# A change to a kernel

A Trainium2 kernel in raw Bass. Each change is traced through the code before it is run; then its result is given, and at the end why.

## The inputs

From the reference program:

~~~python
kernel_name = 'mk_perceiver_d2_seqx_r8_8d0760'
~~~

The reference program's inputs, by name, type and shape:

~~~text
x: float32 [32, 64, 256]
ctx_512: float32 [32, 1601, 64]
L0_xattn_Wq: float32 [256, 256]
L0_xattn_Wkv_expand: float32 [512, 64]
L0_xattn_Wout: float32 [256, 256]
L0_attn_Wq: float32 [256, 256]
L0_attn_bq: float32 [256]
L0_attn_Wk: float32 [256, 256]
L0_attn_bk: float32 [256]
L0_attn_Wv: float32 [256, 256]
L0_attn_bv: float32 [256]
L0_attn_Wo: float32 [256, 256]
L0_attn_bo: float32 [256]
L0_ffn_w1: float32 [1024, 256]
L0_ffn_w2: float32 [256, 1024]
L1_xattn_Wq: float32 [2048, 256]
L1_xattn_w_kc_q: float32 [16, 128, 192]
L1_xattn_w_kc_kv: float32 [16, 128, 64]
L1_xattn_W_qr: float32 [16, 192, 64]
L1_xattn_W_kr: float32 [16, 64, 64]
L1_xattn_Wo: float32 [256, 2048]
L1_attn_Wq: float32 [256, 256]
L1_attn_Wk: float32 [256, 256]
L1_attn_Wv: float32 [256, 256]
L1_attn_Wo: float32 [256, 256]
L1_ffn_gate_w: float32 [16, 256]
L1_ffn_sgate_w: float32 [1, 256]
L1_ffn_w13: float32 [16, 352, 256]
L1_ffn_w2: float32 [16, 256, 176]
L1_ffn_shared_gate_up_w: float32 [1408, 256]
L1_ffn_shared_down_w: float32 [256, 704]
~~~

## The kernel

This version passes the check below. Parts that the changes do not touch are left out, as marked.

~~~python
import math
from contextlib import ExitStack
import numpy as np
import concourse.bass as bass
from concourse import mybir
F32 = mybir.dt.float32
F32R = mybir.dt.float32r
BF16 = mybir.dt.bfloat16
ALU = mybir.AluOpType
ACT = mybir.ActivationFunctionType
AX = mybir.AxisListType
P = 128
B, S, D = 32, 64, 256
NT = B * S // P
# ... lines 15 to 20 left out
SK = 1601
DCX = 64
# ... lines 23 to 26 left out
class Steps:
    def __init__(self, engine, sem):
        self.engine, self.sem, self.base, self.n = engine, sem, 0, 0
    def start(self, base):
        self.base, self.n = base, 0
# ... lines 32 to 35 left out
    def done(self, instruction):
        instruction.then_inc(self.sem, 1)
        self.n += 1
        self.engine.wait_ge(self.sem, self.base + self.n)
# ... lines 40 to 53 left out
def small_attention(nc, sb, pb, sem, kind, name, w, x_all, const, nth, steps_before):
    ident, identb, maskb, head4, onesbd = (const[k] for k in ("ident", "identb", "maskb", "head4", "onesbd"))
    G = range(SLOTS)
    before = nth * NT
# ... lines 58 to 74 left out
    if kind == "context":
        ctxT = [sb(f"{name}_ctxT{g}", [DCX, P]) for g in G]
# ... lines 77 to 86 left out
    s_ctx = sem("attention_ctx_tile")
# ... lines 88 to 103 left out
    s_x = sem("attention_x_updated")
# ... lines 105 to 111 left out
    def is_first(r):
        return isinstance(r, int) and r == 0
    with nc.Block() as block:
        @block.gpsimd
        def _(pool):
# ... lines 117 to 120 left out
            with pool.Fori(0, ROUNDS) as r:
                for g in G:
                    if kind == "context":
                        pool.wait_ge(s_qk, LEAD + r * SLOTS)
                        pool.wait_ge(s_v, LEAD + r * SLOTS)
                        pool.tensor_copy(ctxT[g][:, :], w["ctx"][:, bass.ds((r * SLOTS + g) * P, P)])\
                            .then_inc(s_ctx, 1)
# ... lines 128 to 131 left out
                if kind == "bias":
                    for g in G:
                        x = x_all[:, bass.ds(r * SLOTS + g, 1), :]
                        pool.wait_ge(s_xn, r * SLOTS + before + g + 1)
                        pool.tensor_tensor(x, x, added[:, :].unsqueeze(1), ALU.add).then_inc(s_xb, 1)
        @block.tensor
        def _(pe):
# ... lines 139 to 141 left out
            def turn_x(r, g):
                pe.wait_ge(s_xn, r * SLOTS + before + g + 1)
                for c in range(DC):
                    last = pe.transpose(front[g][:, c * P:(c + 1) * P], xn[g][:, c * P:(c + 1) * P], ident[:, :])
                last.then_inc(s_xT, 1)
            def project(r, g):
                pe.wait_ge(s_xTc, r * SLOTS + before + g + 1)
                if kind == "context":
                    pe.wait_ge(s_ctx, r * SLOTS + before + g + 1)
# ... lines 151 to 182 left out
            def scores(r, g):
                pe.wait_ge(s_x, LEAD + r * SLOTS + before)
                pe.wait_ge(s_qTc, r * SLOTS + before + g + 1)
                pe.wait_ge(s_kbd, r * SLOTS + before + g + 1)
                for u in range(2):
                    pe.matmul(score[g][:, u, :], identb[:, :], maskb[:, :].unsqueeze(1).broadcast_to([P, 8, S]),
                              start=True, stop=False, skip_group_check=True)
                for c in range(DC):
                    for u in range(2):
                        rows = slice(S * u, S * u + S)
                        for b in range(2):
                            last = pe.matmul(score[g][S * b:S * b + S, u, c * D:(c + 1) * D],
                                             qT[g][rows, c, b * S:(b + 1) * S], kbd[g][rows, c, :, b * S:(b + 1) * S],
                                             start=False, stop=(c == DC - 1), skip_group_check=True)
                last.then_inc(s_sc, 1)
# ... lines 198 to 232 left out
        def _(act):
            def keep_xT(r, g):
                act.wait_ge(s_xT, r * SLOTS + before + g + 1)
                act.copy(xnT[g][:, :, :], front[g][:, 0:D]).then_inc(s_xTc, 1)
            def keep_qk(r, g):
                if kind == "context":
                    act.wait_ge(s_qk, LEAD + r * SLOTS + before + g + 1)
                    act.copy(qk[g][:, :], front[g][:, :]).then_inc(s_qkc, 1)
            def keep_v(r, g):
# ... lines 242 to 248 left out
                act.copy(vbd[g][S:P, :, :, DH:2 * DH], v[S:P, :, :, :]).then_inc(s_vc, 1)
            def keep_qkT(r, g):
                act.wait_ge(s_qT, r * SLOTS + before + g + 1)
                act.copy(qT[g][:, :, :], front[g][:, 0:D]).then_inc(s_qTc, 1)
# ... lines 253 to 260 left out
            def keep_probT(r, g):
                act.wait_ge(s_pT, r * SLOTS + before + g + 1)
                act.copy(probT[g][:, 0:4, :], score[g][:, 0, :])
                act.copy(probT[g][:, 4:8, :], score[g][:, 1, :]).then_inc(s_pTc, 1)
# ... lines 265 to 267 left out
        def _(dve):
            step = Steps(dve, s_dve)
            if nth == 0:
                dve.sem_inc(s_x, LEAD)
            if kind == "bias":
                dve.wait_ge(s_bo, 1)
                dve.tensor_tensor(added[:, :], front[0][:, 0:D], w["bo"][:, :], ALU.add).then_inc(s_boc, 1)
            def normalise(r, slot):
                if slot:
                    return
                x = [x_all[:, bass.ds(r * SLOTS + g, 1), :] for g in G]
                step.each(lambda g: dve.bn_stats(stats[g][:, :], x[g]))
                dve.memset(mv[0][:, 2:3], 0.0)
                step.each(lambda g: dve.bn_aggr(mv[g][:, 0:2], stats[g][:, :]))
                for g in G:
                    dve.tensor_scalar(mv[g][:, 1:2], mv[g][:, 1:2], EPS, None, ALU.add).then_inc(s_var, 1)
                for g in G:
                    dve.wait_ge(s_rstd, r * SLOTS + before + g + 1)
                    dve.tensor_scalar(xn[g][:, :], x[g], mv[g][:, 0:1], rstd[g][:, 0:1], ALU.subtract, ALU.mult)\
                        .then_inc(s_xn, 1)
            def keep_qk(r, g):
# ... lines 289 to 291 left out
                if kind == "bias":
                    dve.tensor_tensor(qk[g][:, :], front[g][:, :], w["bqk"][:, :], ALU.add).then_inc(s_qkc, 1)
                else:
# ... lines 295 to 297 left out
                    dve.tensor_tensor(t1[g][:, :], front[g][:, :], w["cos"][:, :], ALU.mult)
                    dve.tensor_tensor(t2p[:, :, 0], fp[:, :, 1], sn[:, :, 0], ALU.mult)
                    step.done(dve.tensor_tensor(t2p[:, :, 1], fp[:, :, 0], sn[:, :, 1], ALU.mult))
                    dve.tensor_tensor(qk[g][:, :], t1[g][:, :], t2[g][:, :], ALU.add).then_inc(s_qkc, 1)
            def shift(r, g):
# ... lines 303 to 305 left out
                dve.tensor_tensor(prob[g][:, :, :], sc, rmax[g][:, :].unsqueeze(2).broadcast_to([P, H, S]),
                                  ALU.subtract).then_inc(s_shift, 1)
            def scale_heads(r, g):
                dve.wait_ge(s_o, r * SLOTS + before + g + 1)
                step.done(dve.reciprocal(rden[g][:, :], score[g][:, 0, D:2 * D]))
                dve.tensor_tensor(headsT[g][:, :, :], score[g][:, 0, 0:D].rearrange("p (c t) -> p c t", c=DC),
                                  rden[g][:, :].rearrange("p (c t) -> p c t", c=DC), ALU.mult).then_inc(s_on, 1)
            def update_x(r, g):
# ... lines 314 to 317 left out
                dve.tensor_tensor(x, score[g][:, 1, 0:D].unsqueeze(1), x, ALU.add).then_inc(s_x, 1)
# ... lines 319 to 321 left out
            rounds(dve, (normalise, keep_qk),
                   ((normalise, 1), (shift, 0), (keep_qk, 1), (scale_heads, 0), (update_x, 0)), start)
    return steps_before + ROUNDS * dve_steps
CH, CK, CQ = 16, 128, 192
HALF = CQ // 2
CP = CH // 2
# ... lines 328 to 336 stand in the diff
    kept = (sb("cx_wbig", [P, DC, CP, 2 * CQ]), sb("cx_mw", [P, CP, 2, 3, DCX]), sb("cx_wvo", [P, CP, D]))
    shapes = {"wq": [P, CH, D], "wkcq": [P, CH, CQ], "wqrT": [DCX, CH, 2, CQ], "wkrT": [DCX, CH, DCX],
              "wkckv": [P, CH, DCX], "woT": [P, CH, D]}
    raw = {key: prep_sb(f"cx_{key}", shape) for key, shape in shapes.items()}
    return kept, raw, [(raw[key][tuple(slice(None) for _ in shape)], a[f"cx_{key}"])
                       for key, shape in shapes.items()]
def absorb_weights(nc, sem, raw, wbig, mw, wvo):
    wq, wkcq, wqrT, wkrT, wkckv, woT = (raw[key] for key in ("wq", "wkcq", "wqrT", "wkrT", "wkckv", "woT"))
    with ExitStack() as prep:
# ... lines 346 to 355 left out
        def rotated(pe, o, j):
            for cs in range(2):
                for e, tile, rows, cols in ((0, 0, slice(0, P), slice(0, P)), (0, 1, slice(0, 64), slice(P, CQ)),
                                            (1, 1, slice(64, P), slice(P, CQ)), (1, 2, slice(0, P), slice(0, P))):
                    at = (cs * 3 + tile) * DCX
# ... lines 361 to 371 left out
        with nc.Block() as block:
# ... lines 373 to 384 left out
            @block.scalar
            def _(act):
                for n, (_, _, kept, w) in enumerate(jobs):
                    if n % 2 == 1:
                        act.wait_ge(s_made, n + 1)
                        act.copy(kept, bank[n % 8][:, 0:w]).then_inc(s_act, 1)
# ... lines 391 to 401 stand in the diff
    q1 = [sb(f"cx_q1{i}", [P, 2, CP, S], F32R) for i in range(2)]
    q2 = [sb(f"cx_q2{i}", [P, 2, CP, S], F32R) for i in range(2)]
    qs = sb("cx_qs", [DCX, 2, CP, S])
    stats = sb("cx_stats", [P, 6])
    mv = sb("cx_mv", [P, 3])
    rstd = sb("cx_rstd", [P, 1])
# ... lines 408 to 417 left out
    nmh = sb("cx_nmh", [P, PIECES // 2], BF16)
    nml = sb("cx_nml", [P, PIECES // 2], BF16)
    rden = sb("cx_rden", [P, QW])
    summed = sb("cx_summed", [P, CP, S])
    heads = sb("cx_heads", [P, CP, 2, S])
    mx = [pb(f"cx_mx{i}", [P, 2, 512]) for i in range(2)]
# ... lines 424 to 440 stand in the diff
    s_xn = sem("cx_normalised")
    s_xT = sem("cx_x_turned")
    s_xTc = sem("cx_xT_kept")
    s_big = sem("cx_big_queries")
    s_rot = sem("cx_queries_rotated")
    s_eff = sem("cx_queries_made")
# ... lines 447 to 455 left out
    s_st = sem("cx_scores")
    s_exp = sem("cx_exp")
    s_av = sem("cx_values_added")
# ... lines 459 to 461 left out
    s_avk = sem("cx_summed_kept")
    s_hd = sem("cx_heads_scaled")
    s_out = sem("cx_out")
    s_x = sem("cx_x_updated")
    s_dve = sem("cx_dve_step")
    def nk(kt):
# ... lines 468 to 478 stand in the diff
        return kt % RING if kt < NKT - 1 else RING
    def batches(engine, before, batch):
        before()
        batch(0, 0, 0, True, True)
        with engine.Fori(0, NT - 2) as t:
            batch(2 * t + 1, t, 1, True, True)
            batch(2 * t + 2, t + 1, 0, True, True)
        batch(B - 3, NT - 2, 1, True, True)
        batch(B - 2, NT - 1, 0, False, True)
        batch(B - 1, NT - 1, 1, False, False)
    def is_first(n):
        return isinstance(n, int) and n == 0
    with nc.Block() as block:
# ... lines 492 to 511 stand in the diff
            def add(n, kt):
                rows = slice(0, nk(kt))
                pool.wait_ge(s_exp, n * 2 * NKT + 2 * kt + 1)
                if kt == 1:
                    pool.wait_ge(s_sum, n)
# ... lines 517 to 521 left out
            def before():
                for i in range(2):
                    pool.memset(k2[i][DCX:P, :].bitcast(F32), 0.0).then_inc(s_set, 1)
                    pool.memset(q2[i][DCX:P, :, :, :].bitcast(F32), 0.0).then_inc(s_set, 1)
                pool.wait_ge(s_set, 4)
                for i in range(2):
# ... lines 528 to 556 stand in the diff
                if not is_first(t):
                    pe.wait_ge(s_mr, 2 * t * PIECES)
                for c in range(DC):
                    last = pe.transpose(mx[0][:, 0, c * P:(c + 1) * P], xn[:, c * P:(c + 1) * P], ident[:, :])
                last.then_inc(s_xT, 1)
            def big(t, j):
                if j == 0:
                    pe.wait_ge(s_xTc, t + 1)
                if j >= 2:
                    pe.wait_ge(s_rot, t * CP + j - 1)
# ... lines 567 to 572 left out
            def effective(t, j):
                pe.wait_ge(s_rot, t * CP + j + 1)
                at = (j % 4) * P
# ... lines 576 to 584 left out
            def queries(t, j):
                if 2 <= j < CP + 2:
                    effective(t, j - 2)
                if j < CP:
                    big(t, j)
# ... lines 590 to 597 stand in the diff
                    else:
                        pe.wait_ge(s_q1b, t + 1)
                        pe.wait_ge(s_q2b, t + 1)
                if not (is_first(n) and i < 2):
                    pe.wait_ge(s_mr, n * PIECES + max(i - 1, 0))
# ... lines 603 to 614 stand in the diff
                    for part, (w, lo) in enumerate(((nmh, True), (nml, False))):
# ... lines 616 to 635 stand in the diff
                    last = pe.matmul(av[DCX * p:DCX * p + DCX, :], kv[e][0:nk(kt), kt, :],
                                     prob[slot(kt)][0:nk(kt), p, :], start=(kt == 0), stop=(kt == NKT - 1))
                last.then_inc(s_av, 1)
            def denominators(n):
                for p in range(2):
                    pe.wait_ge(s_acc[p], (n + 1) * NSUM)
                pe.wait_ge(s_rowk, min(2 * n + 4, 2 * B) if isinstance(n, int) else 2 * n + 4)
# ... lines 643 to 645 left out
            def out(t):
                pe.wait_ge(s_hd, 2 * t + 2)
                for j in range(CP):
                    last = pe.matmul(misc[:, 0:D], heads[:, j, :, :], wvo[:, j, :],
                                     start=(j == 0), stop=(j == CP - 1))
                last.then_inc(s_out, 1)
# ... lines 652 to 717 stand in the diff
            def keep_queries(t, g):
                act.wait_ge(s_eff, t * CP + 4 * g + 4)
                if g == 0 and not is_first(t):
                    act.wait_ge(s_st, (2 * t - 1) * 2 * NKT)
                    act.wait_ge(s_q2b, t)
                for e in range(2):
                    q = mx[g][DCX * e:DCX * e + DCX, 1, :].rearrange("p (j b s) -> p j b s", b=2, s=S)
                    for up in range(2):
                        act.copy(q1[0][DCX * up:DCX * up + DCX, e, 4 * g:4 * g + 4, :], q[:, :, 0, :])
                    last = act.copy(qs[:, e, 4 * g:4 * g + 4, :], q[:, :, 1, :])
                last.then_inc(s_q1a, 1)
            def odd_queries(t):
                if not is_first(t):
                    act.wait_ge(s_st, 2 * t * 2 * NKT)
# ... lines 732 to 734 left out
            def exps(n, kt):
                rows = slice(0, nk(kt))
                for p in range(2):
                    act.wait_ge(s_st, n * 2 * NKT + 2 * kt + p + 1)
                    if p == 0 and not (is_first(n) and (kt < RING or kt == NKT - 1)):
# ... lines 740 to 745 left out
                        act.wait_ge(s_av, use * NKT + m + 1)
# ... lines 747 to 749 left out
            def keep_rows(n, e, p):
                act.wait_ge(s_row, 2 * n + p + 1)
                act.copy(q2[e][DCX:DCX + 1, p, :, :], misc[0:1, :]).then_inc(s_rowk, 1)
            def keep_summed(n):
                act.wait_ge(s_av, (n + 1) * NKT)
                if not is_first(n):
                    act.wait_ge(s_hd, n)
# ... lines 757 to 769 stand in the diff
                for kt in range(NKT):
# ... lines 771 to 788 stand in the diff
            keep_summed(B - 1)
# ... lines 790 to 808 stand in the diff
                step.done(dve.bn_stats(stats[:, :], x))
                dve.memset(mv[:, 2:3], 0.0)
                step.done(dve.bn_aggr(mv[:, 0:2], stats[:, :]))
                dve.tensor_scalar(mv[:, 1:2], mv[:, 1:2], EPS, None, ALU.add).then_inc(s_var, 1)
                dve.wait_ge(s_rstd, t + 1)
                if not is_first(t):
                    dve.wait_ge(s_xT, t)
                dve.tensor_scalar(xn[:, :], x, mv[:, 0:1], rstd[:, 0:1], ALU.subtract, ALU.mult).then_inc(s_xn, 1)
            def rotate(t, j):
                dve.wait_ge(s_big, t * CP + j + 1)
                if j >= 2:
                    dve.wait_ge(s_eff, t * CP + j - 1)
                q = mx[j % 2][:, 0, 0:3 * P].rearrange("p (m b s) -> p m b s", b=2, s=S)
                for cs in range(2):
                    last = dve.tensor_tensor(turn[j % 2][:, cs, :, :, :], q,
                                             tab[:, cs, :, :].unsqueeze(2).broadcast_to([P, 3, 2, S]), ALU.mult)
                last.then_inc(s_rot, 1)
            def split(t, g):
                dve.wait_ge(s_q1a, 2 * t + g + 1)
                for e in range(2):
                    q = mx[g][DCX * e:DCX * e + DCX, 1, :].rearrange("p (j b s) -> p j b s", b=2, s=S)
                    last = dve.tensor_tensor(q2[0][0:DCX, e, 4 * g:4 * g + 4, :], q[:, :, 0, :],
                                             q1[0][0:DCX, e, 4 * g:4 * g + 4, :].bitcast(F32), ALU.subtract)
                last.then_inc(s_q2a, 1)
            def odd_queries(t):
                dve.wait_ge(s_q1b, t + 1)
                dve.tensor_tensor(q2[1][0:DCX, :, :, :], qs[:, :, :, :], q1[1][0:DCX, :, :, :].bitcast(F32),
                                  ALU.subtract).then_inc(s_q2b, 1)
# ... lines 837 to 840 left out
            def negate_max(n, base):
                step.start(base)
                dve.wait_ge(s_mr, (n + 1) * PIECES)
                step.done(dve.tensor_reduce(nmax[:, :], mhalf[:, :, :], AX.X, ALU.max, negate=True))
                step.done(dve.tensor_copy(nmh[:, :], nmax[:, :]))
                dve.tensor_tensor(nml[:, :], nmax[:, :], nmh[:, :], ALU.subtract).then_inc(s_nm, 1)
            def add(n, kt):
                rows = slice(0, nk(kt))
                dve.wait_ge(s_exp, n * 2 * NKT + 2 * kt + 2)
# ... lines 850 to 856 left out
            def invert(n, half):
                dve.wait_ge(s_sum, n + 1)
                cols = slice(half * QW // 2, (half + 1) * QW // 2)
                dve.reciprocal(rden[:, cols], misc[:, cols]).then_inc(s_rcp, 1)
            def scale_heads(n, e):
                dve.wait_ge(s_rcp, 2 * n + 2)
                dve.wait_ge(s_avk, n + 1)
                dve.tensor_tensor(heads[:, :, e, :], summed[:, :, :], rden[:, :].rearrange("p (j s) -> p j s", s=S),
                                  ALU.mult).then_inc(s_hd, 1)
            def update_x(t):
                dve.wait_ge(s_out, t + 1)
                x = x_all[:, bass.ds(t, 1), :]
                dve.tensor_tensor(x, misc[:, 0:D].unsqueeze(1), x, ALU.add).then_inc(s_x, 1)
            def before():
# ... lines 871 to 918 stand in the diff
            scale_heads(B - 1, 1)
            update_x(NT - 1)
def context_layout(inp, a, rows, spread):
    f = np.float32
    a["cx_wq"] = inp["L1_xattn_Wq"].reshape(CH, CK, D).transpose(1, 0, 2)
    odd = np.concatenate([np.arange(P, CQ), np.arange(P)])
# ... lines 925 to 931 left out
    def angles(n, dim):
        inv = f(1.0) / f(10000.0) ** (np.arange(0, dim, 2, dtype=f) / f(dim))
        g = np.arange(n, dtype=f)[:, None] * inv[None, :].astype(f)
        return np.repeat(np.cos(g), 2, axis=1).astype(f), np.repeat(np.sin(g), 2, axis=1).astype(f)
    cos, sin = angles(S, CQ)
    sin = np.roll(sin, HALF, axis=1) * np.where(np.arange(CQ) < HALF, 1.0, -1.0).astype(f)
    tab = np.stack([cos.T, sin.T], axis=0)
    lo, hi = tab[:, 0:P], tab[:, P:CQ]
# ... lines 940 to 950 stand in the diff
    for g in range(SLOTS):
        dve.tensor_scalar(back[g], amax[g], 1.0 / 127.0, None, ALU.mult)
    step.each(lambda g: dve.reciprocal(inv[g], amax[g]))
    step.each(lambda g: dve.tensor_scalar(inv[g], inv[g], 127.0, None, ALU.mult))
    step.each(lambda g: dve.tensor_scalar(tmp[g], rows[g], inv[g], ROUND, ALU.mult, ALU.add))
    step.each(lambda g: dve.tensor_scalar(tmp[g], tmp[g], ROUND, 127.0, ALU.subtract, ALU.min))
    for g in range(SLOTS):
        dve.tensor_scalar(q_out[g], tmp[g], -128.0, None, ALU.max).then_inc(signal, 1)
def quantised_mlp(nc, sb, pb, sem, a, x_all, const, sem_later, later):
    ident = const["ident"]
# ... lines 961 to 968 left out
    with ExitStack() as prep:
        def psb(nm, shape, dt=F32):
            return prep.enter_context(nc.sbuf_tensor(nm, shape, dt))
        def ppb(nm, shape, dt=F32):
# ... lines 973 to 985 left out
        load(nc, sem("f0_loaded"), [(w1[:, :, :], a["f0_w1"]), (w2[:, :, :], a["f0_w2"])], sem_later, later)
# ... lines 987 to 1053 left out
    s_x = sem("f0_x_updated")
    s_dve = sem("f0_dve_step")
    steps_ahead, dve_steps = 9, 16
    with nc.Block() as block:
# ... lines 1058 to 1065 left out
        def _(pe):
# ... lines 1067 to 1085 left out
            def down_product(r, g):
                pe.wait_ge(s_y2Tc, r * SLOTS + g + 1)
                if not (isinstance(r, int) and r == 0):
                    pe.wait_ge(s_x, r * SLOTS)
# ... lines 1090 to 1094 left out
        def _(act):
            def keep_y1T(r, g):
                act.wait_ge(s_y1T, r * SLOTS + g + 1)
                act.copy(y1T[g][:, :, :], turned[g][:, 0:DC, :]).then_inc(s_y1Tc, 1)
# ... lines 1099 to 1101 left out
            def keep_y2T(r, g):
                act.wait_ge(s_y2T, r * SLOTS + g + 1)
                act.copy(y2T[g][:, :, :], turned[g][:, :, :]).then_inc(s_y2Tc, 1)
            rounds(act, (keep_y1T, gelu), ((keep_y1T, 1), (keep_y2T, 0), (gelu, 1)))
        @block.vector
        def _(dve):
            step = Steps(dve, s_dve)
            def normalise(r, slot):
                if slot:
                    return
                x = [x_all[:, bass.ds(r * SLOTS + g, 1), :] for g in G]
                step.each(lambda g: dve.bn_stats(stats[g][:, :], x[g]))
                dve.memset(mv[0][:, 2:3], 0.0)
                step.each(lambda g: dve.bn_aggr(mv[g][:, 0:2], stats[g][:, :]))
                for g in G:
                    dve.tensor_scalar(mv[g][:, 1:2], mv[g][:, 1:2], EPS, None, ALU.add).then_inc(s_var, 1)
                dve.wait_ge(s_rstd, r * SLOTS + SLOTS)
                step.each(lambda g: dve.tensor_scalar(xn[g][:, :], x[g], mv[g][:, 0:1], rstd[g][:, 0:1],
                                                      ALU.subtract, ALU.mult))
                quantise_rows(dve, step, [xn[g][:, :] for g in G], [y1[g][:, :] for g in G],
                              [amax[g][:, 0:1] for g in G], [inv[g][:, 0:1] for g in G],
                              [back[g][:, 0:1] for g in G], [tmp[g][:, 0:D] for g in G], s_y1)
            def hidden(r, g):
                dve.wait_ge(s_up, r * SLOTS + g + 1)
                dve.scalar_tensor_tensor(out=hid[g][:, :], in0=up[g][:, :], scalar=back[g][:, 0:1], in1=s1row[:, :],
                                         op0=ALU.mult, op1=ALU.mult).then_inc(s_hid, 1)
# ... lines 1128 to 1134 left out
            def update_x(r, g):
# ... lines 1136 to 1141 left out
                for g in G:
                    x = x_all[:, bass.ds(r * SLOTS + g, 1), :]
                    dve.tensor_tensor(x, tmp[g][:, 0:D].unsqueeze(1), x, ALU.add).then_inc(s_x, 1)
# ... lines 1145 to 1155 left out
    before = sb("moe_before", [P, E, E])
# ... lines 1157 to 1160 left out
def experts_mlp(nc, sb, pb, sem, x_all, const, wgu, wd, wr, before):
    ident = const["ident"]
# ... lines 1163 to 1202 left out
    s_x = sem("moe_x_updated")
# ... lines 1204 to 1211 left out
    with nc.Block() as block:
# ... lines 1213 to 1224 left out
        def _(pe):
            pe.sem_inc(s_turn, LEAD)
            def turn_x(t, g):
                pe.wait_ge(s_xn, t + 1)
                for c in range(DC):
                    last = pe.transpose(front[:, c * P:(c + 1) * P], xn[g][:, c * P:(c + 1) * P], ident[:, :])
                last.then_inc(s_xT, 1)
# ... lines 1232 to 1257 left out
            def down(t, q):
                pe.wait_ge(s_turnc, LEAD + t * NQ + q + 1)
                if q == 0:
                    pe.wait_ge(s_x, LEAD + t)
# ... lines 1262 to 1285 left out
        def _(act):
            act.sem_inc(s_turnc, LEAD)
            def keep_xT(t, g):
                act.wait_ge(s_xT, t + 1)
                act.copy(xnT[g][:, :, :], front[:, 0:D]).then_inc(s_xTc, 1)
# ... lines 1291 to 1320 left out
        def _(dve):
            step = Steps(dve, s_dve)
            dve.sem_inc(s_hid, LEAD)
            dve.sem_inc(s_x, LEAD)
            def normalise(t, g):
                x = x_all[:, bass.ds(t, 1), :]
                step.done(dve.bn_stats(stats[g][:, :], x))
                dve.memset(mv[g][:, 2:3], 0.0)
                step.done(dve.bn_aggr(mv[g][:, 0:2], stats[g][:, :]))
                dve.tensor_scalar(mv[g][:, 1:2], mv[g][:, 1:2], EPS, None, ALU.add).then_inc(s_var, 1)
                dve.wait_ge(s_rstd, t + 1)
                dve.tensor_scalar(xn[g][:, :], x, mv[g][:, 0:1], rstd[g][:, 0:1], ALU.subtract, ALU.mult)\
                    .then_inc(s_xn, 1)
# ... lines 1334 to 1337 left out
            def coefficients(t, g):
# ... lines 1339 to 1350 left out
                dve.scalar_tensor_tensor(out=coef[g][:, 0:E], in0=rank[g][:, :], scalar=float(TOPK), in1=rw[g][:, 0:E],
                                         op0=ALU.is_lt, op1=ALU.mult).then_inc(s_cf, 1)
            def hidden(t, g, e):
# ... lines 1354 to 1358 left out
                dve.scalar_tensor_tensor(out=hid[:, e * FE:(e + 1) * FE], in0=silu[e % RING][:, :],
                                         scalar=coef[g][:, k:k + 1], in1=gu[e % RING][:, FE:2 * FE],
                                         op0=ALU.mult, op1=ALU.mult).then_inc(s_hid, 1)
            def update_x(t):
                dve.wait_ge(s_acc, t + 1)
                x = x_all[:, bass.ds(t, 1), :]
                dve.tensor_tensor(x, acc[:, 0:D].unsqueeze(1), x, ALU.add).then_inc(s_x, 1)
# ... lines 1366 to 1394 left out
def load(nc, sem_loaded, pairs, sem_later=None, later=()):
    with nc.Block() as block:
        @block.sync
        def _(sp):
            for dst, src in pairs[0::2]:
                sp.dma_start(dst, src).then_inc(sem_loaded, 16)
            for dst, src in later:
                sp.dma_start(dst, src).then_inc(sem_later, 16)
            sp.wait_ge(sem_loaded, 16 * len(pairs))
        @block.scalar
        def _(act):
            for dst, src in pairs[1::2]:
                act.dma_start(dst, src).then_inc(sem_loaded, 16)
# ... lines 1408 to 1424 left out
def perceiver(nc, a, out):
    with ExitStack() as whole:
        semaphores = {}
        def sem(name):
            if name not in semaphores:
                semaphores[name] = whole.enter_context(nc.semaphore(name))
            return semaphores[name]
        def holder(stack):
            def sb(name, shape, dt=F32):
                return stack.enter_context(nc.sbuf_tensor(name, shape, dt))
            def pb(name, shape, dt=F32):
                return stack.enter_context(nc.psum_tensor(name, shape, dt))
            return sb, pb
        sb, _ = holder(whole)
        x_all = sb("x_all", [P, NT, D])
        const = {
            "ident": sb("ident", [P, P]),
# ... lines 1442 to 1492 left out
def _layout(inp):
# ... lines 1494 to 1525 left out
    cos, sin = np.cos(angle).astype(f), np.sin(angle).astype(f)
# ... lines 1527 to 1541 left out
~~~

## The check

Each version is built for the chip and then run in the instruction-level simulator with its race detector on. The run must end, and the outputs must be finite and agree with the reference within bounds. A version can fail by a data race, a semaphore race, a deadlock, NaN or inf, wrong values, a read of memory that it has not written, or a refusal by the build. The simulator fills memory that was never written with NaN and refuses most reads of bytes that still belong to an earlier tile.

## Change 1, to the kernel above

~~~diff
--- before.py
+++ after.py
@@ -328,9 +328,9 @@
 QW = CP * S
 SKP = 1608
 KQ = SKP // 4
-KC = 402
-NKC = SKP // KC
 NKT = -(-SK // P)
+SKT = NKT * P
+KROUNDS = 4
 NSUM = NKT - 1
 PIECES = 16
 def context_weights(sb, prep_sb, a):
@@ -391,11 +391,13 @@
 def context_attention(nc, sb, pb, sem, a, x_all, const, wbig, mw, wvo):
     ident = const["ident"]
     tab = sb("cx_tab", [P, 2, 3, S])
-    kcos = sb("cx_kcos", [DCX, SKP])
-    ksin = sb("cx_ksin", [DCX, SKP])
-    ctx = sb("cx_ctx", [DCX, SKP])
-    ctxr = sb("cx_ctxr", [DCX, SKP])
-    kr = sb("cx_kr", [DCX, SKP])
+    kcos = sb("cx_kcos", [P, NKT, DCX])
+    ksin = sb("cx_ksin", [P, NKT, DCX])
+    ctx = sb("cx_ctx", [P, NKT, DCX])
+    ctxr = sb("cx_ctxr", [P, NKT, DCX])
+    kr = sb("cx_kr", [P, NKT, DCX])
+    khl = sb("cx_khl", [P, NKT, 2, DCX])
+    kp = [sb(f"cx_kp{i}", [P, SKT], F32R) for i in range(2)]
     k1 = [sb(f"cx_k1{i}", [P, SKP], F32R) for i in range(2)]
     k2 = [sb(f"cx_k2{i}", [P, SKP], F32R) for i in range(2)]
     kv = [sb(f"cx_kv{i}", [P, NKT, DCX]) for i in range(2)]
@@ -424,17 +426,18 @@
     st = [pb(f"cx_st{e}", [P, 512]) for e in range(2)]
     av = pb("cx_av", [P, 512])
     misc = pb("cx_misc", [P, 512])
-    load(nc, sem("cx_loaded"), [(tab[:, :, :, :], a["cx_tab"]), (kcos[:, :], a["cx_kcos"]),
-                                (ksin[:, :], a["cx_ksin"])])
+    load(nc, sem("cx_loaded"), [(tab[:, :, :, :], a["cx_tab"]), (kcos[:, :, :], a["cx_kcos"]),
+                                (ksin[:, :, :], a["cx_ksin"])])
     s_set = sem("cx_padding_set")
     s_one = sem("cx_ones_set")
     s_ctx = sem("cx_context_loaded")
     s_rope = sem("cx_context_turned")
     s_kr = sem("cx_keys_summed")
-    s_k1 = sem("cx_kh_kept")
-    s_k2 = sem("cx_k2_kept")
+    s_kh = sem("cx_kh_kept")
     s_kl = sem("cx_kl_kept")
     s_kt = sem("cx_keys_transposed")
+    s_kp = sem("cx_turned_keys_kept")
+    s_kd = [sem("cx_even_keys_moved"), sem("cx_odd_keys_moved")]
     s_kv = sem("cx_kv_kept")
     s_var = sem("cx_variance")
     s_rstd = sem("cx_rstd_made")
@@ -468,11 +471,13 @@
         return min(P, SK - kt * P)
     HEADS_AT = 2
     OUT_AT = 4
+    SUM_AT = 4
+    NORM_AT = 5
     TURN_AT = 6
+    QUERIES_AT = 7
     ROWS_AT = NKT - 3
-    SUM_AT = (8, 9, 11, 12)
     def pieces(e, kt, third):
-        start, end = 3 * (5 if e else 3), 3 * ROWS_AT
+        start, end = (9, 3 * ROWS_AT) if e else (4, 3 * QUERIES_AT)
         first = lambda k: min(max(0, -(-(k - start) * PIECES // (end - start))), PIECES)
         return range(first(3 * kt + third), first(3 * kt + third + 1))
     def slot(kt):
@@ -492,20 +497,33 @@
         @block.sync
         def _(sp):
             def fetch(n):
-                sp.dma_start(ctx[:, :], a["cx_ctxT"][bass.ds(n, 1), :, :]).then_inc(s_ctx, 16)
-                sp.dma_start(ctxr[:, :], a["cx_ctxrT"][bass.ds(n, 1), :, :]).then_inc(s_ctx, 16)
-            fetch(0)
-            with sp.Fori(1, B) as n:
-                sp.wait_ge(s_kr, n * NKC)
-                fetch(n)
+                sp.dma_start(ctx[:, :, :], a["cx_ctxN"][bass.ds(n, 1), :, :, :]).then_inc(s_ctx, 16)
+                sp.dma_start(ctxr[:, :, :], a["cx_ctxrN"][bass.ds(n, 1), :, :, :]).then_inc(s_ctx, 16)
+            def move(n, e):
+                sp.wait_ge(s_kp, KROUNDS * (n + 1))
+                if not isinstance(n, int) or n >= 2:
+                    sp.wait_ge(s_st, (n - 1) * 2 * NKT)
+                sp.dma_start(k1[e][:, :].bitcast(F32), kp[e][:, 0:SKP].bitcast(F32)).then_inc(s_kd[e], 16)
+                sp.dma_start(k2[e][0:DCX, :].bitcast(F32), kp[e][0:DCX, 0:SKP].bitcast(F32)).then_inc(s_kd[e], 16)
+            def before():
+                fetch(0)
+                sp.wait_ge(s_kr, 1)
+                fetch(1)
+                sp.wait_ge(s_set, 6)
+                move(0, 0)
+            def batch(n, t, e, more, next):
+                if more:
+                    sp.wait_ge(s_kr, n + 2)
+                    fetch(n + 2)
+                if next:
+                    move(n + 1, 1 - e)
+            batches(sp, before, batch)
         @block.gpsimd
         def _(pool):
-            def rotate(n, c):
-                cols = slice(c * KC, (c + 1) * KC)
-                if c == 0:
-                    pool.wait_ge(s_ctx, 32 * n + 32)
-                pool.tensor_tensor(ctx[:, cols], ctx[:, cols], kcos[:, cols], ALU.mult)
-                pool.tensor_tensor(ctxr[:, cols], ctxr[:, cols], ksin[:, cols], ALU.mult).then_inc(s_rope, 1)
+            def rotate(n):
+                pool.wait_ge(s_ctx, 32 * n + 32)
+                pool.tensor_tensor(ctx[:, :, :], ctx[:, :, :], kcos[:, :, :], ALU.mult)
+                pool.tensor_tensor(ctxr[:, :, :], ctxr[:, :, :], ksin[:, :, :], ALU.mult).then_inc(s_rope, 1)
             def root(t):
                 pool.wait_ge(s_var, t + 1)
                 pool.tensor_tensor(rstd[:, :], mv[:, 1:2], const["minus_half"][:, 0:1], ALU.pow).then_inc(s_rstd, 1)
@@ -528,29 +546,25 @@
                     pool.memset(k2[i][DCX:DCX + 1, :].bitcast(F32), 1.0).then_inc(s_set, 1)
                 pool.wait_ge(s_set, 6)
                 root(0)
-                for n in range(2):
-                    for c in range(NKC):
-                        rotate(n, c)
+                rotate(0)
+                rotate(1)
             def batch(n, t, e, more, next):
                 for kt in range(1, NKT):
                     add(n, kt)
-                    if more and kt % 2 == 1 and 3 <= kt < 3 + 2 * NKC:
-                        rotate(n + 2, kt // 2 - 1)
-                    if more and e == 0 and kt == ROWS_AT:
+                    if kt == SUM_AT - 1 and more:
+                        rotate(n + 2)
+                    if kt == NORM_AT and more and e == 0:
                         root(t + 1)
             batches(pool, before, batch)
         @block.tensor
         def _(pe):
-            def turn_keys(n, q):
-                pe.wait_ge(s_kr, (n + 1) * NKC)
-                if q == 1:
-                    pe.wait_ge(s_kv, 2 * n + 1)
-                for kt in range(8 * q, min(8 * q + 8, NKT)):
-                    o, keys = misc[0:nk(kt), (kt % 8) * DCX:(kt % 8 + 1) * DCX], kr[:, kt * P:kt * P + nk(kt)]
-                    if kt == 8 * q:
-                        pe.matmul(o, keys, ident[0:DCX, 0:DCX], start=True, stop=True)
-                    else:
-                        last = pe.transpose(o, keys, ident[0:DCX, 0:DCX])
+            def turn_keys(n, r):
+                if r == 0:
+                    pe.wait_ge(s_kl, n + 1)
+                else:
+                    pe.wait_ge(s_kp, KROUNDS * n + r)
+                for kt in range(4 * r, min(4 * r + 4, NKT)):
+                    last = pe.transpose(misc[:, kt % 4 * P:(kt % 4 + 1) * P], khl[:, kt, :, :], ident[:, :])
                 last.then_inc(s_kt, 1)
             def turn_x(t):
                 pe.wait_ge(s_xn, t + 1)
@@ -590,8 +604,7 @@
             def max_scores(t, n, e, i):
                 b = i % 2
                 if i == 0:
-                    pe.wait_ge(s_kl, n + 1)
-                    pe.wait_ge(s_k2, n + 1)
+                    pe.wait_ge(s_kp, KROUNDS * (n + 1))
                     if e == 0:
                         pe.wait_ge(s_q1a, 2 * t + 2)
                         pe.wait_ge(s_q2a, 2 * t + 2)
@@ -603,12 +616,15 @@
                 q = q1[e][:, :, :, :].rearrange("p e j s -> p (e j s)")[:, (i // 2) * P:(i // 2 + 1) * P]
                 for h in range(2):
                     lo = (2 * b + h) * KQ
-                    last = pe.matmul(mx[b][:, h, 0:KQ], q, k1[e][:, lo:lo + KQ], start=True, stop=True)
+                    last = pe.matmul(mx[b][:, h, 0:KQ], q, kp[e][:, lo:lo + KQ], start=True, stop=True)
                 last.then_inc(s_mx, 1)
-            def max_rows(n, p):
+            def max_rows(n, p, more):
                 if p == 0:
                     pe.wait_ge(s_nm, n + 1)
-                    pe.wait_ge(s_kv, 2 * n + 2)
+                    if more:
+                        pe.wait_ge(s_kp, KROUNDS * (n + 2))
+                    else:
+                        pe.wait_ge(s_x, NT - 1)
                 else:
                     pe.wait_ge(s_rowk, 2 * n + 1)
                 for i in range(4):
@@ -616,20 +632,21 @@
                         last = pe.matmul(misc[0:1, i * P:(i + 1) * P], w[:, 4 * p + i:4 * p + i + 1], identb[:, :],
                                          start=(part == 0), stop=(part == 1))
                 last.then_inc(s_row, 1)
-            def scores(n, e, kt, p):
+            def scores(n, t, e, kt, p):
                 keys = slice(kt * P, kt * P + nk(kt))
                 g = 2 * kt + p
                 if not (is_first(n) and g < 2):
                     pe.wait_ge(s_exp, n * 2 * NKT + g - 1)
                 if g == 0:
                     pe.wait_ge(s_rowk, 2 * n + 2)
+                    pe.wait_ge(s_kd[e], 32 * t + 32)
                 pe.matmul(st[p][0:nk(kt), :], k1[e][:, keys], q1[e][:, p, :, :], start=True, stop=False)
                 pe.matmul(st[p][0:nk(kt), :], k2[e][:, keys], q2[e][:, p, :, :], start=False, stop=True)\
                     .then_inc(s_st, 1)
             def values(n, e, kt):
                 pe.wait_ge(s_exp, n * 2 * NKT + 2 * kt + 2)
                 if kt == 0:
-                    pe.wait_ge(s_kv, 2 * n + 2)
+                    pe.wait_ge(s_kv, n + 1)
                     if not is_first(n):
                         pe.wait_ge(s_avk, n)
                 for p in range(2):
@@ -652,66 +669,69 @@
             def before():
                 pe.wait_ge(s_set, 6)
                 pe.wait_ge(s_one, 1)
-                turn_keys(0, 0)
-                turn_keys(0, 1)
+                for r in range(KROUNDS):
+                    turn_keys(0, r)
                 turn_x(0)
                 for j in range(CP + 2):
                     queries(0, j)
                 for i in range(PIECES):
                     max_scores(0, 0, 0, i)
-                max_rows(0, 0)
-                max_rows(0, 1)
-                scores(0, 0, 0, 0)
-                scores(0, 0, 0, 1)
+                for r in range(KROUNDS):
+                    turn_keys(1, r)
+                max_rows(0, 0, True)
+                max_rows(0, 1, True)
+                scores(0, 0, 0, 0, 0)
+                scores(0, 0, 0, 0, 1)
             def batch(n, t, e, more, next):
                 for kt in range(NKT):
-                    if kt == 0 and more and e == 1:
-                        turn_x(t + 1)
                     for third in range(3):
                         if third == 2:
                             values(n, e, kt)
                         elif kt + 1 < NKT:
-                            scores(n, e, kt + 1, third)
+                            scores(n, t, e, kt + 1, third)
                         elif next:
-                            scores(n + 1, 1 - e, 0, third)
-                        if more and e == 1 and third < 2 and kt <= CP // 2:
-                            queries(t + 1, 2 * kt + third)
+                            scores(n + 1, t + e, 1 - e, 0, third)
+                        if more and e == 0 and third < 2 and 0 <= kt - QUERIES_AT <= CP // 2:
+                            queries(t + 1, 2 * (kt - QUERIES_AT) + third)
                         if next:
                             for i in pieces(e, kt, third):
                                 max_scores(t + e, n + 1, 1 - e, i)
+                    if kt == QUERIES_AT - 1 and more and e == 0:
+                        turn_x(t + 1)
                     if kt == 0 and not is_first(n):
                         denominators(n - 1)
                     if kt == OUT_AT and e == 0 and not is_first(n):
                         out(t - 1)
-                    if kt in (TURN_AT, TURN_AT + 1) and next:
+                    if 0 <= kt - TURN_AT < KROUNDS and more:
                         if kt == TURN_AT and not is_first(n):
                             if e == 0:
                                 pe.wait_ge(s_x, t)
                             else:
                                 pe.wait_ge(s_hd, n)
-                        turn_keys(n + 1, kt - TURN_AT)
+                        turn_keys(n + 2, kt - TURN_AT)
                     if kt in (ROWS_AT, ROWS_AT + 1) and next:
-                        max_rows(n + 1, kt - ROWS_AT)
+                        max_rows(n + 1, kt - ROWS_AT, more)
             batches(pe, before, batch)
             denominators(B - 1)
             out(NT - 1)
         @block.scalar
         def _(act):
-            def keep_keys(n, e, k, s_k):
-                act.wait_ge(s_kr, (n + 1) * NKC)
+            def keep_kh(n):
+                act.wait_ge(s_kr, n + 1)
+                if not is_first(n):
+                    act.wait_ge(s_kt, KROUNDS * n)
+                act.copy(khl[:, :, 0, :].bitcast(F32R), kr[:, :, :]).then_inc(s_kh, 1)
+            def keep_kv(n, e):
+                act.wait_ge(s_kr, n + 1)
                 if not isinstance(n, int) or n >= 2:
-                    act.wait_ge(s_st, (n - 1) * 2 * NKT)
-                act.copy(k[e][0:DCX, :], kr[:, :]).then_inc(s_k, 1)
-            def keep_kv(n, e, q):
-                act.wait_ge(s_kt, 2 * n + q + 1)
-                if q == 0:
-                    if not isinstance(n, int) or n >= 2:
-                        act.wait_ge(s_av, (n - 1) * NKT)
-                    act.copy(kv[e][:, 0:8, :], misc[:, :]).then_inc(s_kv, 1)
-                else:
-                    m = nk(NKT - 1)
-                    act.copy(kv[e][:, 8:NKT - 1, :], misc[:, 0:(NKT - 9) * DCX])
-                    act.copy(kv[e][0:m, NKT - 1, :], misc[0:m, (NKT - 9) * DCX:(NKT - 8) * DCX]).then_inc(s_kv, 1)
+                    act.wait_ge(s_av, (n - 1) * NKT)
+                act.copy(kv[e][:, :, :], kr[:, :, :]).then_inc(s_kv, 1)
+            def keep_turned(n, t, e, r):
+                act.wait_ge(s_kt, KROUNDS * n + r + 1)
+                if r == 0 and (not isinstance(n, int) or n >= 2):
+                    act.wait_ge(s_kd[e], 32 * t)
+                w = P * (min(4 * r + 4, NKT) - 4 * r)
+                act.copy(kp[e][:, 4 * r * P:4 * r * P + w], misc[:, 0:w]).then_inc(s_kp, 1)
             def keep_x(t):
                 act.wait_ge(s_xT, t + 1)
                 act.copy(xnT[:, :, :], mx[0][:, 0, 0:D]).then_inc(s_xTc, 1)
@@ -757,13 +777,16 @@
                 act.copy(summed[:, :, :], av[:, :]).then_inc(s_avk, 1)
             def before():
                 act.wait_ge(s_set, 6)
-                keep_keys(0, 0, k1, s_k1)
-                keep_keys(0, 0, k2, s_k2)
-                keep_kv(0, 0, 0)
-                keep_kv(0, 0, 1)
+                keep_kh(0)
+                keep_kv(0, 0)
+                for r in range(KROUNDS):
+                    keep_turned(0, 0, 0, r)
                 keep_x(0)
                 for g in range(2):
                     keep_queries(0, g)
+                keep_kh(1)
+                for r in range(KROUNDS):
+                    keep_turned(1, 0, 1, r)
                 keep_rows(0, 0, 0)
                 keep_rows(0, 0, 1)
             def batch(n, t, e, more, next):
@@ -771,18 +794,18 @@
                     exps(n, kt)
                     if kt == 0 and not is_first(n):
                         keep_summed(n - 1)
-                    if kt == 0 and more and e == 1:
-                        keep_x(t + 1)
                     if kt == 0 and e == 0:
                         odd_queries(t)
-                    if kt == 0 and next:
-                        keep_keys(n + 1, 1 - e, k1, s_k1)
-                    if kt == 1 and next:
-                        keep_keys(n + 1, 1 - e, k2, s_k2)
-                    if kt in (3, 4) and more and e == 1:
-                        keep_queries(t + 1, kt - 3)
-                    if kt in (TURN_AT + 1, TURN_AT + 2) and next:
-                        keep_kv(n + 1, 1 - e, kt - TURN_AT - 1)
+                    if kt in (0, 1) and more and e == 1:
+                        keep_queries(t + 1, kt)
+                    if kt == 2 and next:
+                        keep_kv(n + 1, 1 - e)
+                    if kt == SUM_AT and more:
+                        keep_kh(n + 2)
+                    if kt == QUERIES_AT and more and e == 0:
+                        keep_x(t + 1)
+                    if 0 <= kt - TURN_AT - 1 < KROUNDS and more:
+                        keep_turned(n + 2, t + 1, e, kt - TURN_AT - 1)
                     if kt in (ROWS_AT + 1, ROWS_AT + 2) and next:
                         keep_rows(n + 1, 1 - e, kt - ROWS_AT - 1)
             batches(act, before, batch)
@@ -790,19 +813,14 @@
         @block.vector
         def _(dve):
             step = Steps(dve, s_dve)
-            def sum_keys(n, c):
-                cols = slice(c * KC, (c + 1) * KC)
-                dve.wait_ge(s_rope, n * NKC + c + 1)
-                if c == 0 and not is_first(n):
-                    dve.wait_ge(s_k2, n)
-                    dve.wait_ge(s_kt, 2 * n)
-                    dve.wait_ge(s_kl, n)
-                dve.tensor_tensor(kr[:, cols], ctx[:, cols], ctxr[:, cols], ALU.add).then_inc(s_kr, 1)
-            def keep_kl(n, e):
-                dve.wait_ge(s_k1, n + 1)
-                dve.wait_ge(s_kr, (n + 1) * NKC)
-                dve.tensor_tensor(k1[e][DCX:P, :], kr[:, :], k1[e][0:DCX, :].bitcast(F32), ALU.subtract)\
-                    .then_inc(s_kl, 1)
+            def sum_keys(n):
+                dve.wait_ge(s_rope, n + 1)
+                if not is_first(n):
+                    dve.wait_ge(s_kv, n)
+                dve.tensor_tensor(kr[:, :, :], ctx[:, :, :], ctxr[:, :, :], ALU.add).then_inc(s_kr, 1)
+            def keep_kl(n):
+                dve.wait_ge(s_kh, n + 1)
+                dve.tensor_tensor(khl[:, :, 1, :], kr[:, :, :], khl[:, :, 0, :], ALU.subtract).then_inc(s_kl, 1)
             def normalise(t, base):
                 step.start(base)
                 x = x_all[:, bass.ds(t, 1), :]
@@ -871,48 +889,47 @@
                 dve.memset(ones[:, :], 1.0)
                 dve.tensor_copy(identb[:, :], ident[:, :]).then_inc(s_one, 1)
                 normalise(0, 0)
-                for c in range(NKC):
-                    sum_keys(0, c)
-                keep_kl(0, 0)
+                sum_keys(0)
+                keep_kl(0)
                 for j in range(CP):
                     rotate(0, j)
                     if j == 5:
                         split(0, 0)
                 split(0, 1)
-                for c in range(NKC):
-                    sum_keys(1, c)
+                sum_keys(1)
+                keep_kl(1)
                 for i in range(PIECES):
                     reduce_max(0, i)
                 negate_max(0, 2)
             def batch(n, t, e, more, next):
-                base = 4 + 6 * t + (4 if e else 0)
+                base = 4 + 6 * t
                 for kt in range(NKT):
                     for third in range(3):
                         if third == 1 and kt:
                             add(n, kt)
-                        if third < 2 and more and e == 1 and kt < CP // 2:
-                            rotate(t + 1, 2 * kt + third)
+                        if third < 2 and more and e == 0 and 0 <= kt - QUERIES_AT < CP // 2:
+                            rotate(t + 1, 2 * (kt - QUERIES_AT) + third)
                         if next:
                             for i in pieces(e, kt, third):
                                 reduce_max(n + 1, i)
                     if kt == 0 and e == 0:
                         odd_queries(t)
-                    if kt == 1 and next:
-                        keep_kl(n + 1, 1 - e)
+                    if kt in (1, 2) and more and e == 1:
+                        split(t + 1, kt - 1)
                     if kt in (HEADS_AT, HEADS_AT + 1) and not is_first(n):
                         invert(n - 1, kt - HEADS_AT)
                         if kt == HEADS_AT + 1:
                             scale_heads(n - 1, 1 - e)
-                    if kt in (3, 4) and more and e == 1:
-                        split(t + 1, kt - 3)
+                    if kt == SUM_AT and more:
+                        sum_keys(n + 2)
+                    if kt == SUM_AT + 1 and more:
+                        keep_kl(n + 2)
                     if kt == OUT_AT + 1 and e == 0 and not is_first(n):
                         update_x(t - 1)
-                    if more and kt in SUM_AT:
-                        sum_keys(n + 2, SUM_AT.index(kt))
-                    if more and e == 0 and kt == ROWS_AT:
-                        normalise(t + 1, base + (2 if next else 0))
+                    if kt == NORM_AT and more and e == 0:
+                        normalise(t + 1, base)
                     if next and kt == ROWS_AT - 1:
-                        negate_max(n + 1, base)
+                        negate_max(n + 1, base + (4 if e else 2 if more else 0))
             batches(dve, before, batch)
             invert(B - 1, 0)
             invert(B - 1, 1)
@@ -940,11 +957,12 @@
     a["cx_tab"] = np.stack([lo, np.concatenate([hi, hi], axis=1), lo], axis=2).transpose(1, 0, 2, 3)
     cos, sin = angles(SK, DCX)
     sin = sin * np.where(np.arange(DCX) < DCX // 2, -1.0, 1.0).astype(f)
-    at = np.minimum(np.arange(SKP), SK - 1)
-    a["cx_kcos"], a["cx_ksin"] = cos[at].T, sin[at].T
-    ctxT = inp["ctx_512"][:, at, :].transpose(0, 2, 1)
-    a["cx_ctxT"] = ctxT
-    a["cx_ctxrT"] = np.roll(ctxT, DCX // 2, axis=1)
+    at = np.minimum(np.arange(SKT), SK - 1)
+    def tiles(m):
+        return np.moveaxis(m[..., at, :].reshape(m.shape[:-2] + (NKT, P, DCX)), -2, -3)
+    a["cx_kcos"], a["cx_ksin"] = tiles(cos), tiles(sin)
+    a["cx_ctxN"] = tiles(inp["ctx_512"])
+    a["cx_ctxrN"] = tiles(np.roll(inp["ctx_512"], DCX // 2, axis=2))
 def quantise_rows(dve, step, rows, q_out, amax, inv, back, tmp, signal):
     step.each(lambda g: dve.tensor_reduce(amax[g], rows[g], AX.X, ALU.max, apply_absolute_value=True))
     step.each(lambda g: dve.tensor_scalar(amax[g], amax[g], 1e-5, None, ALU.max))
~~~

### Trace

1. Hunks in order.
- Constants: `SKT` = 13*128 = 1664, `KROUNDS` = 4; `pieces` gets new limits; `SUM_AT`, `NORM_AT`, `QUERIES_AT` move work.
- Tiles: `kcos/ksin/ctx/ctxr/kr` become [128,13,64]; `khl`, `kp[2]` are new.
- Semaphores: `s_kh`, `s_kp`, `s_kd[2]` replace `s_k1`, `s_k2`.
- Sync: `fetch`, and `move` (DMA `kp` to `k1`, `k2`).
- Pool: one `rotate` per batch; `root` moves to kt 5.
- PE: `turn_keys` in four rounds through `misc`; `max_scores` reads `kp`; `scores` waits on `s_kd`; queries move to the even batch.
- ACT: `keep_kh`, `keep_kv`, `keep_turned`.
- DVE: `sum_keys`, `keep_kl`, step bases.
- Host: `tiles`.

2. Layout. `tiles` reshapes keys to (13,128,64) and moves the 128 axis forward, giving [128,13,64], which matches `ctx`. The roll by 32 stays on the feature axis. Key kt*128+p lands at partition p, tile kt, so `kr` is already what `kv` used to hold after its transpose. Indices above 1600 repeat the last key, so everything is finite. `kp` receives w = 512, 512, 512, 128 columns, covering all 1664; `max_scores` reads at most 4*402 = 1608. Every byte is written.

3. Values. `khl[:, :, 0, :]` holds the F32R-rounded key and half 1 the remainder. The transpose puts half 0 on partitions 0–63 and half 1 on 64–127, the old `k1` arrangement. `k2` rows 0–63 get the rounded half; rows 64 up keep the memsets guarded by `s_set` 6. The values agree with the old form.

4. Legality. Is the [128,2,64] transpose input acceptable? It is contiguous, 128 columns, and `out` already gives PE `heads[:, j, :, :]` as a stationary operand. Its output is 128 fp32 columns in one bank, four per 2 KiB. The DMAs bitcast both sides to F32, so nothing casts on the sync queue. No DMA touches PSUM. The Pool operations are SBUF only. What remains is the builder's treatment of a three-dimensional transpose input, a small doubt.

5. Space. Old five tiles: 5*6432 = 32160 bytes. New: 5*3328 + 6656 + 2*6656 = 36608. Growth is 4448 bytes; the total cannot be formed from the printed lines.

6. `ctx` reuse. `fetch(n+2)` waits `s_kr` ≥ n+2, so `sum_keys(n+1)` has read both tiles. `rotate(n)` waits `32 * n + 32`; the next fetch cannot start before `s_kr` n+1, which follows that rotate, so increments cannot be mixed. Closed.

7. `kr` reuse. `sum_keys(n)` waits only `s_kv` ≥ n. Readers of n-1 are `keep_kh`, `keep_kl`, `keep_kv`. ACT runs `keep_kh(n-1)` a batch ahead of `keep_kv(n-1)`; DVE itself waited on `s_kh` in `keep_kl(n-1)`. First trip: `sum_keys(1)` needs `s_kv` 1, from `keep_kv(0)` in `before`. `sum_keys(2)`, batch 0 kt 4, needs 2, from ACT kt 2. Closed.

8. `khl` reuse. `keep_kh(n)` waits `s_kt` ≥ 4n, all four turns of n-1. Those turns followed `s_kl`, so `keep_kl(n-1)` is done too. `keep_kl(n)` follows `s_kh` n+1. Closed.

9. `kp` reuse. `keep_turned(2,1,0,0)` waits `s_kd[0]` ≥ 32, both 16-count DMAs of `move(0,0)`. In general 32*(t+1) is exactly all moves of that parity up to n. Could `max_scores(n)` still read `kp[e]`? It was issued in batch n-1; the `s_kt` awaited comes from a later PE transpose, and the Trainium skill's TensorE page states matmuls start and complete in program order. Closed.

10. `k1`/`k2` reuse. `move(n)` waits `s_st` ≥ (n-1)*26, all scores through n-2, the last readers of that parity. `scores` waits `32 * t + 32`, called with `t + e` for n+1: for n=1, t=0, e=1, it is 64 on `s_kd[0]`, the second even move. The next move on that semaphore needs later `s_kp` and `s_st`, so no early increments meet it. This is the full count the skill's DMA page demands. Closed.

11. `misc`. In batch n: denominators at kt 0 (after `s_rowk` 2n+2), inverts at 2–3, `out` at 4, turns at 6–9, rows at 10–11. Turn 0 waits `s_x` t when e=0 and `s_hd` n when e=1; both follow the last DVE read. Turn r waits `s_kp` 4(n+2)+r, so ACT has emptied the bank. `max_rows(n+1,0)` waits 4(n+3). In batch 30, without turns, it waits `s_x` 15, given by `update_x(14)` at kt 5. In batch 0 the earlier use is `keep_rows(0)`, covered by the `s_rowk` wait in `scores`. Closed.

12. `mx`. Even batch: `pieces` start 4, end 21, so kt 1 third 1 to kt 6 third 2. `turn_x(t+1)` after kt 6 waits `s_mr` 2(t+1)*16, every piece reduced. Queries use indices 0–9 at kt 7–11. ACT `keep_queries` at odd kt 0, 1 and DVE `split` at kt 1, 2 read them. Odd pieces start at k=9, kt 3, and piece 0 waits `s_q1a` and `s_q2a` at 2t+2 with t+1 passed. All 16 pieces finish by kt 9. Closed.

13. `q1[0]`, `qs`. `keep_queries(t+1,0)` waits `s_st` ≥ (2t+1)*26, scores of batch 2t done, and `s_q2b` t+1, so DVE has read `qs`. Closed.

14. Circular waits, middle batch. Pool `rotate(n+2)` after `add(n,3)`; DVE `sum_keys` kt 4; ACT `keep_kh` after `exps(n,4)`; DVE `keep_kl` kt 5; PE turn 0 at kt 6. Does ACT blocked at kt 4 starve PE? PE at kt 4 needs only exps of tile 4, already issued, so DVE reaches `sum_keys`. ACT `keep_turned` r at kt 7+r follows PE turn r at 6+r. ACT kt 10 empties round 3, PE kt 10 then issues row 0, ACT kt 11 keeps it, PE kt 11 row 1, ACT kt 12 keeps it, PE kt 12 starts `scores(n+1)`. `normalise` and `root` both at kt 5 feed `turn_x` at kt 6. No cycle.

15. Start and end. DVE `keep_kl(1)` needs `keep_kh(1)`, which ACT issues after `keep_queries(0, ...)`; PE supplies those before stalling on `s_mr`. PE turns of batch 1 follow `s_kl` 2. Last `fetch`, `rotate`, turns reach n=31 from batch 29; last `move` is in batch 30.

16. Step counts. `before` gives 4. Even batch: normalise at base, negate at base+2; odd: base+4; six per t. Batch 30 has no normalise: base 4+90 = 94, the actual count. Closed.

17. Weighing. No fault was found. The riskiest access is `keep_turned` rewriting `kp[e]` under two readers, closed by `act.wait_ge(s_kd[e], 32 * t)` plus the PE order behind `s_kt`. Residual doubts are the SBUF total and the three-dimensional transpose input. The forecast is a pass.

Verdict before the run: it passes the check (chance of passing: 83 in 100).

### Result

The version passed the check. It also gave the right result on a Trainium2 chip.

## Why change 1 passed

A near version failed with a semaphore race:

~~~text
SemaphoreRace: PE (I-3189) waits for semaphore $164 cx_keys_moved >= 64, which can be met by SP (I-2172) (incremented it to 48), SP (I-2173) (incremented it to 64) and also by SP (I-2200) (incremented it to 80), SP (I-2201) (incremented it to 96): on hardware the wait may pass after either.
~~~

From that version to this one (the hunks that bear on the fault; 6 others are left out):

~~~diff
--- before.py
+++ after.py
@@ -438,5 +438,5 @@
     s_kt = sem("cx_keys_transposed")
     s_kp = sem("cx_turned_keys_kept")
-    s_kd = sem("cx_keys_moved")
+    s_kd = [sem("cx_even_keys_moved"), sem("cx_odd_keys_moved")]
     s_kv = sem("cx_kv_kept")
     s_var = sem("cx_variance")
@@ -502,10 +502,8 @@
             def move(n, e):
                 sp.wait_ge(s_kp, KROUNDS * (n + 1))
-                if isinstance(n, int) and n == 1:
-                    sp.wait_ge(s_kd, 32)
                 if not isinstance(n, int) or n >= 2:
                     sp.wait_ge(s_st, (n - 1) * 2 * NKT)
-                sp.dma_start(k1[e][:, :].bitcast(F32), kp[e][:, 0:SKP].bitcast(F32)).then_inc(s_kd, 16)
-                sp.dma_start(k2[e][0:DCX, :].bitcast(F32), kp[e][0:DCX, 0:SKP].bitcast(F32)).then_inc(s_kd, 16)
+                sp.dma_start(k1[e][:, :].bitcast(F32), kp[e][:, 0:SKP].bitcast(F32)).then_inc(s_kd[e], 16)
+                sp.dma_start(k2[e][0:DCX, :].bitcast(F32), kp[e][0:DCX, 0:SKP].bitcast(F32)).then_inc(s_kd[e], 16)
             def before():
                 fetch(0)
@@ -642,5 +640,5 @@
                 if g == 0:
                     pe.wait_ge(s_rowk, 2 * n + 2)
-                    pe.wait_ge(s_kd, 32 * n + 32)
+                    pe.wait_ge(s_kd[e], 32 * t + 32)
                 pe.matmul(st[p][0:nk(kt), :], k1[e][:, keys], q1[e][:, p, :, :], start=True, stop=False)
                 pe.matmul(st[p][0:nk(kt), :], k2[e][:, keys], q2[e][:, p, :, :], start=False, stop=True)\
@@ -729,8 +727,8 @@
                     act.wait_ge(s_av, (n - 1) * NKT)
                 act.copy(kv[e][:, :, :], kr[:, :, :]).then_inc(s_kv, 1)
-            def keep_turned(n, e, r):
+            def keep_turned(n, t, e, r):
                 act.wait_ge(s_kt, KROUNDS * n + r + 1)
                 if r == 0 and (not isinstance(n, int) or n >= 2):
-                    act.wait_ge(s_kd, 32 * (n - 1))
+                    act.wait_ge(s_kd[e], 32 * t)
                 w = P * (min(4 * r + 4, NKT) - 4 * r)
                 act.copy(kp[e][:, 4 * r * P:4 * r * P + w], misc[:, 0:w]).then_inc(s_kp, 1)
~~~

The riskiest spot is the completion count of `move`. In the near version every move raised one `cx_keys_moved`. PE's wait for 64, from `32 * n + 32` at n=1, was meant for move 1, which raises the count to 48 and 64. Move 2 (to 80 and 96) waited only for `s_kp` 12, which follows ACT's `32 * (n - 1)` = 32 (move 0), and for `s_st` ≥ 26, the scores of batch 0. PE issues those scores before its wait for 64. Nothing ordered move 2's increments after that wait, nor after move 1 had landed. The message names exactly those four DMAs.

This version gives each parity its own semaphore. PE's wait for batch 1 is `s_kd[1]` ≥ 32. The next increments of `s_kd[1]` come from move 3, which waits `s_st` ≥ 52, all scores of batch 1, and those follow PE's wait. ACT's `act.wait_ge(s_kd[e], 32 * t)` is safe too: the next move of that parity needs the `s_kp` that ACT raises after it.

The rule comes from the message, and the Trainium skill's DMA page agrees: two DMAs in flight on one semaphore can fill each other's count. The near version on a chip: not run.

The trace in hindsight. The forecast was right. Step 10 decided it: `move` needs `s_st` from scores that follow PE's wait on that parity, though it gives this as "later `s_kp` and `s_st`" without naming move 3's count of 52. Step 9 closes the ACT side.

Step 7 is false in "waits only `s_kv` ≥ n": `sum_keys` also has `dve.wait_ge(s_rope, n + 1)`. Step 12 is false in "to kt 6 third 2": with start 4 and end 21, `first(19)` is 15 and `first(20)` is 16, so piece 15 falls at k=19, kt 6 third 1. Neither changes the result.

The result settles step 4's transpose input and step 5's space total, which could not be formed from the printed lines.

To carry over. When alternating buffers are filled by DMAs that may overlap, check whether the next fill's increments are ordered after the wait meant for the previous fill or after the increments that wait counts; if neither, one semaphore per buffer, with the refill gated on work issued after that wait, keeps the counts apart.
